# Spline graph convolution, then graph attention with normalised feed-forward blocks

A Trainium2 kernel in raw Bass, and a series of changes to it. Each change is traced through the code, then its result is given.

The kernel cuts 100000 nodes into 125 partitions and 50000 edges into five blocks of five chunks, and it works through phases of software-pipelined turns. Pool issues indirect DMAs that gather node rows into the five slots of `ring` and scatter finished rows to `x1_table` and `out`, while the sync queue loads indices and streams node rows. The tensor engine transposes, centres and multiplies, the scalar engine evacuates and applies functions, and the vector engine runs the reductions, segment scans and normalisation. `region1` and `region2` are reused from phase to phase under several names, for example `w0_bd`, `denom` and `rows_out`. Every cross-engine order is an explicit semaphore, with one DMA semaphore per slot for `ring`, `index`, `nodes` and the scatters.

## The inputs

The reference program's inputs, by name, type and shape:

~~~text
x: float32 [100000, 32]
src: int32 [50000]
dst: int32 [50000]
edge_attr_2: float32 [50000, 2]
L0_gnn_weight: float32 [9, 32, 32]
L0_gnn_root_w: float32 [32, 32]
L0_gnn_root_b: float32 [32]
L1_gnn_W_gat: float32 [32, 256]
L1_gnn_att_src: float32 [8, 32]
L1_gnn_att_dst: float32 [8, 32]
L1_gnn_bias_gat: float32 [32]
L1_gnn_w1: float32 [32, 128]
L1_gnn_b1: float32 [128]
L1_gnn_w2: float32 [128, 32]
L1_gnn_b2: float32 [32]
L1_gnn_g1: float32 [32]
L1_gnn_be1: float32 [32]
L1_gnn_g2: float32 [32]
L1_gnn_be2: float32 [32]
~~~

## The kernel

This version passes the check below. Parts that the changes do not touch are left out, as marked.

~~~python
import concourse.bass as bass
from concourse import mybir
from concourse.alu_op_type import AluOpType as ALU
from contextlib import ExitStack
F32 = mybir.dt.float32
I32 = mybir.dt.int32
ACT = mybir.ActivationFunctionType
AX = mybir.AxisListType
N, E, F, H, HID, KS = 100000, 50000, 32, 8, 128, 9
P = 125
TN = N // P
NB, NJ, CE = 5, 5, 16
SE = NJ * CE
TE = NB * SE
NC = NB * NJ
CN = TN // NC
W = CE * F
G = CE // 4
GF = 4 * F
WT = G * P
EPS = 1e-5
SLOPE = 0.2
DMAS = 16 * CE
N_BOOT = 6 * 4 + 2 + 2 + 2 + 4
HALVES = 2 * NJ
UNIT_AT = (0, 1, 3, 4, 6, 7, 9)
UNIT_AT_D = (0, 1, 2)
NU, ND = len(UNIT_AT), len(UNIT_AT_D)
SLOTS = NU + ND
assert NB * SLOTS * CE == TN and SLOTS == 2 * NJ
CREDIT = 4
class Uses:
    def __init__(self, depth=1):
        self.depth, self.base, self.n = depth, 0, 0
    def next(self):
        self.at = self.base + self.n
        self.room = self.at + CREDIT - min(self.n, self.depth - 1)
        bank = self.n % self.depth
        self.n += 1
        return self.at, bank
    def loop(self, b, per):
        self.first = self.base + self.n
        self.base, self.n = self.first + b * per, 0
    def end(self, times, per):
        assert self.n == per, (self.n, per)
        self.base, self.n = self.first + times * per, 0
    def restart(self):
        self.base, self.n = self.base + self.n, 0
DIFF_T = (0, 3, 0, 3, 0)
NORMED = (2, 0)
HE = (0, 3, 4, 0, 3)
B_USES = dict(t=3 * NU + 5 * NJ, c=3 * NU + 4 * NJ, f=4 * NU, n=3 * NU + 2 * NJ)
D_USES = dict(t=2 * NJ + 3 * ND, c=2 * NJ + 3 * ND, f=4 * ND, n=NJ + 3 * ND)
def node_stages(starts, waves, w):
    at = {}
    for stage, lag in (("n3", 2), ("n2", 1), ("n1", 0)):
        for u, start in enumerate(starts):
            if (start + lag) % waves == w:
                at[stage] = (u, start + lag >= waves)
    return at
def turn(h, first=False, last=False):
    at = node_stages(UNIT_AT, HALVES, h)
    for stage, lag in ((("e3", 1), ("e1", 0)) if h % 2 == 0 else (("e4", 1), ("e2", 0))):
        at[stage] = ((h // 2 - lag) % NJ, h // 2 < lag)
    return {stage: (n, back) for stage, (n, back) in at.items() if not (first and back or last and not back)}
def gnn_program(nc, x, src, dst, edge_attr, w0, root_w, root_b, w_gat, att_src, att_dst, bias_gat,
                w1, b1, w2, b2, g1, be1, g2, be2, out):
    x1_table = nc.dram_tensor("x1_table", [N, F], F32, kind="Internal").ap()
    x1_plain = nc.dram_tensor("x1_plain", [P, TN * F], F32, kind="Internal").ap()
    x1_dst = nc.dram_tensor("x1_dst", [NC, P, W], F32, kind="Internal").ap()
    base_dst = nc.dram_tensor("base_dst", [NC, P, W], F32, kind="Internal").ap()
    x_rows = x.rearrange("(p t) f -> p (t f)", p=P)
    x1_rows = x1_table[0:N, :].rearrange("(p t) f -> p (t f)", p=P)
    out_rows = out.rearrange("(p t) f -> p (t f)", p=P)
    edge_slots = lambda a: a.rearrange("(b p s) -> p b s", b=NB, p=P)
    with ExitStack() as ctx:
        sb = lambda name, shape, dt=F32: ctx.enter_context(nc.sbuf_tensor(name, shape, dt))
        ps = lambda name: ctx.enter_context(nc.psum_tensor(name, [128, 512], F32))
        sem = lambda name: ctx.enter_context(nc.semaphore(name))
        region1 = sb("region1", [128, TE * F])
        region2 = sb("region2", [128, TE * F])
        msgs = diff = region1
        beta = region2[:, 0:H * TE]
        self_logit = region2[:, H * TE:2 * H * TE]
        denom = region2[:, 2 * H * TE:3 * H * TE]
        masked = region2[:, 3 * H * TE:4 * H * TE]
        weighted = region2[:, 3 * H * TE:3 * H * TE + 2048]
        flat2 = lambda at, n: region2[:, 2 * H * TE + at * W:2 * H * TE + (at + n) * W].rearrange("p (k w) -> p k w", w=W)
        rows_out, base_out, spare = flat2(0, NJ), flat2(NJ, 2), flat2(NJ + 2, 3)
        basis = region2[:, 0:TE * KS]
        products = region2[:, TE * KS:TE * KS + 2 * KS * GF]
        w0_bd = region2[:, 5904:5904 + KS * GF]
        attr = region1[:, 0:800]
        hats = region1[:, 800:3200]
# ... lines 95 to 97 left out
        row_i = region1[0:1, 6500:6500 + 2 * NB * P].bitcast(I32)
        dst_i = region1[:, 7800:7800 + TE].bitcast(I32)
        dst_f = region1[:, 8200:8200 + TE]
        att = region1[:, 8600:8600 + 2 * H * F].rearrange("p (k c) -> p k c", k=2)
        gat = region1[:, 9200:9200 + H * F]
        ring = sb("ring", [128, NJ, W])
        index = sb("index", [128, NJ, CE], I32)
        index_out = sb("index_out", [128, NJ, CE], I32)
        nodes = sb("nodes", [128, NJ, 2 * W])
        xT = sb("xT", [128, 3, WT]); hT = sb("hT", [128, 5, WT])
        sq = sb("sq", [128, 4, W]); hrow = sb("hrow", [128, 4, W])
        var = sb("var", [128, 5, CE]); std = sb("std", [128, 5, CE]); rstd = sb("rstd", [128, 5, CE])
        hid = sb("hid", [128, 4, WT])
        stage = sb("stage", [128, W])
        ident = sb("ident", [128, 128]); ident_bias = sb("ident_bias", [128, 128]); center = sb("center", [128, GF])
        root_bd = sb("root_bd", [128, GF])
        gat_bd = sb("gat_bd", [128, H * GF])
        base_bd = sb("base_bd", [128, GF])
        att_vec = sb("att_vec", [128, 2 * H])
        att_bd = sb("att_bd", [128, 4, 2 * H]); src_bd = sb("src_bd", [128, 4, H])
# ... lines 118 to 121 left out
        g2_b = sb("g2_b", [128, F]); be2_b = sb("be2_b", [128, F])
        cont = sb("cont", [128, TE]); cont_next = sb("cont_next", [128, TE])
        head = sb("head", [128, TE]); tail = sb("tail", [128, TE])
        degree = sb("degree", [128, TE])
        scatter_to = sb("scatter_to", [128, TE], I32)
        row_cont = sb("row_cont", [33, NB * P]); row_pass = sb("row_pass", [33, NB * P])
        row_pass_back = sb("row_pass_back", [33, NB * P])
        tails = sb("tails", [128, 2 * NB * (F + 1)]); tails_row = sb("tails_row", [33, 1 + P])
        carry_in = sb("carry_in", [33, P]); carry_row = sb("carry_row", [128, P]); carry_last = sb("carry_last", [33, 1])
        carry = sb("carry", [128, 2 * NB * (F + 1)])
        next_i = sb("next_i", [128, NB], I32)
        a_ends, a_in = region2[0:F + 1, 0:1 + 2 * NB * P], region2[0:F + 1, 1280:1280 + NB * P]
        a_carry = region2[0:F + 1, 1920:1920 + NB * P], region2[0:F + 1, 2560:2560 + NB * P]
        flat = nodes[0:H, :, :].rearrange("p j w -> p (j w)")
        s_ends, s_in, s_carry = flat[:, 0:1 + 2 * NB * P], (flat[:, 1280:1280 + NB * P], flat[:, 1920:1920 + NB * P]), \
            (flat[:, 2560:2560 + NB * P], flat[:, 3200:3200 + NB * P])
        T = [ps(f"T{i}") for i in range(2)]
        C = [ps(f"C{i}") for i in range(2)]
        V = [ps(f"V{i}") for i in range(4)]
        VE = [V[0], V[1], C[1], T[1]]
        edges_in = sem("edges_in"); ends_in = sem("ends_in")
        boot_dma = sem("boot_dma"); boot_pool = sem("boot_pool"); boot_dve = sem("boot_dve")
        boot_pe = sem("boot_pe"); boot_act = sem("boot_act")
        ring_dma = [sem(f"ring_dma{j}") for j in range(NJ)]
        index_in = [sem(f"index_in{j}") for j in range(NJ)]
        ring_used = sem("ring_used")
        ring_filled = sem("ring_filled")
        nodes_in = [sem(f"nodes_in{j}") for j in range(NJ)]
        nodes_ready = sem("nodes_ready")
        base_ready = sem("base_ready")
        rows_used = sem("rows_used")
        nodes_out = [sem(f"nodes_out{j}") for j in range(NJ)]
        unit_in = [sem(f"unit_in{k}") for k in range(SLOTS)]
        unit_out = [sem(f"unit_out{k}") for k in range(SLOTS)]
        unit_done = sem("unit_done")
        x1_ready = sem("x1_ready")
        x1_saved = [sem(f"x1_saved{j}") for j in range(NJ)]
        rows_landed = [sem(f"rows_landed{j}") for j in range(NJ)]
        base_saved = [sem(f"base_saved{k}") for k in range(2)]
# ... lines 161 to 174 left out
        block = ctx.enter_context(nc.Block())
        unit = lambda t, k: t[0:P, k, :]
        squares = lambda k: unit(sq, k) if k < 4 else unit(spare, 0)
        normed = lambda k: unit(hrow, k) if k < 4 else unit(spare, 1)
        summed = unit(spare, 2)
        place = lambda k: nodes[0:P, k // 2, k % 2 * W:(k % 2 + 1) * W]
        BOOT = 0
        @block.sync
        def _(sp):
            n = [0]
            def load(to, frm, done=None, **kw):
                sp.dma_start(to, frm, **kw).then_inc(done or boot_dma, 16)
                n[0] += done is None
            def index_load(of, b, j, done):
                if done is not None:
                    sp.wait_ge(ring_dma[j], done)
                rows = of.rearrange("(b p j s) -> b p j s", b=NB, p=P, j=NJ)
                sp.dma_start(index[0:P, j, :], rows[b, :, j, :] if isinstance(b, int) else rows[bass.ds(b, 1), :, j, :]).then_inc(index_in[j], 16)
            for j in range(NJ):
                index_load(src, 0, j, None)
            load(dst_i[0:P, :].rearrange("p (b s) -> p b s", b=NB), edge_slots(dst), edges_in)
            load(attr[0:P, :].rearrange("p (b s) -> p b s", b=NB), edge_attr.rearrange("(b p s) a -> p b (s a)", b=NB, p=P), edges_in)
            for j in range(NJ):
                sp.dma_start(nodes[0:P, j, :], x_rows[:, j * 2 * W:(j + 1) * 2 * W]).then_inc(nodes_in[j], 16)
            sp.wait_ge(boot_dve, 1)
            ends = dst.rearrange("(c s) -> s c", s=SE)
            load(row_i[0:1, 0:NB * P], ends[0:1, :], ends_in, allow_slow_non_contiguous=True)
            load(row_i[0:1, NB * P:2 * NB * P], ends[SE - 1:SE, :], ends_in, allow_slow_non_contiguous=True)
            first = ends[0, :].rearrange("(b p) -> p b", b=NB)
            load(next_i[0:P - 1, :], first[1:P, :], ends_in, allow_slow_non_contiguous=True)
            load(next_i[P - 1:P, 0:NB - 1], first[0:1, 1:NB], ends_in, allow_slow_non_contiguous=True)
            sp.wait_ge(boot_pool, 3)
            for t in range(4):
                q = slice(t * F, (t + 1) * F)
                load(w0_bd[q, :].rearrange("f (k t o) -> f k t o", k=KS, t=4)[:, :, t, :], w0.rearrange("k f o -> f k o"))
                load(root_bd[q, q], root_w)
                load(gat[q, :], w_gat)
                load(w1_q[q, t, :], w1)
                load(cols[q, 1:2], g1.rearrange("(f a) -> f a", a=1))
                load(cols[q, 2:3], be1.rearrange("(f a) -> f a", a=1))
            load(cols[:, 0:1], b1.rearrange("(f a) -> f a", a=1))
            load(w2_c[:, :], w2)
            for k, v in enumerate((att_src, att_dst)):
                load(att[:, k, :], v.rearrange("(a h) f -> a (h f)", a=1).to_broadcast([128, H * F]))
            for k, v in enumerate((g2, be2)):
                load((g2_b, be2_b)[k][0:P, :], v.rearrange("(a f) -> a f", a=1).to_broadcast([P, F]))
            for k, v in enumerate((bias_gat, b2)):
                load(bias_row[0:1, k, 0:F], v.rearrange("(a f) -> a f", a=1))
            load(nodes[P:P + 1, :, :].rearrange("a j (s f) -> a (j s) f", f=F),
                 root_b.rearrange("(a b f) -> a b f", a=1, b=1).to_broadcast([1, NJ * 2 * CE, F]))
            load(ring[P:P + 1, :, :].rearrange("a j (s f) -> a (j s) f", f=F),
                 root_b.rearrange("(a b f) -> a b f", a=1, b=1).to_broadcast([1, NJ * CE, F]))
            assert n[0] == N_BOOT, n[0]
            def a_chunk(b, j, more):
                c = b * NJ + j
                index_load(src if more else dst, b + 1 if more else 0, j, (b + 1) * DMAS)
                sp.wait_ge(nodes_ready, c + 1)
                for to in (x1_rows, x1_plain):
                    sp.dma_start(to[:, bass.ds(c * 2 * W, 2 * W)], nodes[0:P, j, :]).then_inc(nodes_out[j], 16)
                if more:
                    sp.wait_ge(nodes_out[j], (b + 1) * 32)
                    sp.dma_start(nodes[0:P, j, :], x_rows[:, bass.ds((c + NJ) * 2 * W, 2 * W)]).then_inc(nodes_in[j], 16)
            sp.wait_ge(boot_dve, 2)
            with sp.Fori(0, NB - 1) as b:
                for j in range(NJ):
                    a_chunk(b, j, True)
            for j in range(NJ):
                a_chunk(NB - 1, j, False)
            def unit_load(u, k):
                sp.dma_start(place(k), x1_plain[:, bass.ds(u * W, W)]).then_inc(unit_in[k], 16)
            def unit_store(u, k, count):
                sp.wait_ge(unit_done, count)
                sp.dma_start(out_rows[:, bass.ds(u * W, W)], place(k)).then_inc(unit_out[k], 16)
# ... lines 248 to 253 left out
            def b_turn(b, h, at, more):
# ... lines 255 to 264 left out
                if "e2" in at:
                    j = at["e2"][0]
                    sp.wait_ge(x1_ready, b * NJ + j + 1)
                    sp.dma_start(x1_dst[bass.ds(b * NJ + j, 1), :, :].rearrange("a p w -> (a p) w"), unit(rows_out, j)).then_inc(x1_saved[j], 16)
                if "e4" in at:
                    j, back = at["e4"]
# ... lines 271 to 278 left out
            for h in range(HALVES):
                b_turn(NB - 1, h, turn(h), False)
            for h in range(2):
                b_turn(NB, h, turn(h, last=True), False)
            def d_turn(b, w, more):
                if more:
# ... lines 285 to 295 left out
            for w in range(NJ):
                d_turn(NB - 1, w, False)
            def e_load(c, j):
                sp.dma_start(nodes[0:P, j, 0:W], x1_dst[bass.ds(c, 1), :, :].rearrange("a p w -> (a p) w")).then_inc(nodes_in[j], 16)
                sp.dma_start(nodes[0:P, j, W:2 * W], base_dst[bass.ds(c, 1), :, :].rearrange("a p w -> (a p) w")).then_inc(nodes_in[j], 16)
# ... lines 301 to 313 left out
            for j in range(NJ):
                sp.wait_ge(ring_dma[j], 4 * NB * DMAS)
        @block.gpsimd
        def _(pool):
            pool.memset(ident[:, :], 0.0).then_inc(boot_pe, 1)
            pool.memset(w0_bd[:, :], 0.0).then_inc(boot_pool, 1)
            pool.memset(root_bd[:, :], 0.0).then_inc(boot_pool, 1)
            pool.memset(w1_q[:, :, :], 0.0).then_inc(boot_pool, 1)
            pool.wait_ge(boot_pe, 1)
            pool.affine_select(out=ident[:, :], in_=ident[:, :], compare_op=ALU.not_equal, fill=1.0, base=0,
                               pattern=[[-1, 128]], channel_multiplier=1).then_inc(boot_pool, 1)
            pool.wait_ge(boot_pool, 4)
            pool.affine_select(out=ident_bias[:, :], in_=ident[:, :], compare_op=ALU.is_gt, fill=1.0, base=P,
                               pattern=[[0, 128]], channel_multiplier=-1).then_inc(boot_pool, 1)
            pool.iota(scatter_to[:, :], pattern=[[P * SE, NB], [1, SE]], base=N, channel_multiplier=SE).then_inc(boot_pool, 1)
            last_row = pool.to_reg(N - 1)
            def gather(table, j):
                pool.sem_inc(cleared, 1)
                for s in range(CE):
                    pool.indirect_dma_start(
                        out=ring[0:P, j, s * F:(s + 1) * F], out_offset=None, in_=table,
                        in_offset=bass.IndirectOffsetOnAxis(ap=index[0:P, j, s:s + 1], axis=0)).then_inc(ring_dma[j], 16)
            def gather_phase(table, phase, used):
                with pool.Fori(0, NB) as b:
                    for j in range(NJ):
                        pool.wait_ge(index_in[j], 16 * NB * phase + 16 * (b + 1))
                        pool.wait_ge(ring_used, NC * used + b * NJ + j + 1)
                        gather(table, j)
            gather_phase(x[:, :], 0, 0)
            def gather_dst(b, j):
                pool.wait_ge(index_in[j], 16 * NB + 16 * (b + 1))
                pool.wait_ge(ring_used, NC + b * NJ + j + 1)
                gather(x[:, :], j)
            def scatter_x1(c, j):
                pool.wait_ge(x1_ready, c + 1)
                pool.sem_inc(cleared, 1)
                for s in range(CE):
                    pool.indirect_dma_start(
                        out=x1_table[:, :], out_offset=bass.IndirectOffsetOnAxis(ap=index_out[0:P, j, s:s + 1], axis=0),
                        in_=rows_out[0:P, j, s * F:(s + 1) * F], in_offset=None,
                        bounds_check=last_row, oob_is_err=False).then_inc(rows_landed[j], 16)
            for j in range(NJ):
                gather_dst(0, j)
            for j in range(NJ):
                pool.wait_ge(nodes_out[j], NB * 32)
            with pool.Fori(0, NB - 1) as b:
                for j in range(NJ):
                    scatter_x1(b * NJ + j, j)
                    gather_dst(b + 1, j)
            for j in range(NJ):
                scatter_x1((NB - 1) * NJ + j, j)
            for j in range(NJ):
                pool.wait_ge(rows_landed[j], NB * DMAS)
            gather_phase(x1_table[0:N, :], 2, 2)
            for k in range(SLOTS):
                pool.wait_ge(unit_out[k], 16 * NB)
            with pool.Fori(0, NB) as b:
                for j in range(NJ):
                    pool.wait_ge(ring_filled, b * NJ + j + 1)
                    pool.sem_inc(cleared, 1)
                    for s in range(CE):
                        pool.indirect_dma_start(
                            out=out[:, :], out_offset=bass.IndirectOffsetOnAxis(ap=index_out[0:P, j, s:s + 1], axis=0),
                            in_=ring[0:P, j, s * F:(s + 1) * F], in_offset=None,
                            bounds_check=last_row, oob_is_err=False).then_inc(ring_dma[j], 16)
        @block.tensor
        def _(pe):
            tq, cq, vq, fq = Uses(2), Uses(2), Uses(4), Uses(4)
            mm = nc.tensor.matmul
            pe.sem_inc(ring_used, NJ)
            def transpose(rows, then=None):
                at, bank = tq.next()
                pe.wait_ge(t_done, tq.room)
                for g in range(G):
                    i = nc.tensor.transpose(T[bank][:, g * P:(g + 1) * P], rows[:, g * GF:(g + 1) * GF], ident[0:P, 0:P])
                    i.then_inc(t_ready, 1) if g == G - 1 else None
                return at
            def product(cols_T, right, n=GF, bias=None, plus=None, t_at=None, frees=None):
                at, bank = cq.next()
                pe.wait_ge(c_done, cq.room)
                if t_at is not None:
                    pe.wait_ge(t_done, t_at + 1 + CREDIT)
# ... lines 396 to 408 left out
            for m in range(2):
                for q, (lo, hi) in enumerate(((0, 4 * P), (4 * P, NB * P))):
                    to = V[1][0:33, m * 128:m * 128 + P] if q else V[2 * m][0:33, 0:4 * P]
                    mm(to, ones[0:1, 0:33], row_s[0:1, m * NB * P + lo:m * NB * P + hi],
                       start=True, stop=True).then_inc(boot_pe, 1)
            pe.wait_ge(boot_dma, 16 * N_BOOT)
            nc.tensor.transpose(V[3][:, 256:256 + GF], root_bd[:, :], ident[:, :]).then_inc(boot_pe, 1)
            pe.wait_ge(t_done, CREDIT)
            def hidden(nT, quarters=range(4)):
                for t in quarters:
                    at, bank = fq.next()
                    pe.wait_ge(f_done, fq.room)
                    mm(V[4 - fq.depth + bank][:, 0:WT], w1_q[:, t, :], nT, start=True, stop=True).then_inc(f_ready, 1)
            def back_product(nT):
# ... lines 423 to 425 left out
                for g in range(G):
                    mm(C[bank][0:P, g * GF:(g + 1) * GF], nT[:, g * P:(g + 1) * P], center[:, :], start=False, stop=True, skip_group_check=True)
                for t in range(4):
                    pe.wait_ge(f_done, fq.at - 3 + t + 1 + CREDIT)
                    for g in range(G):
                        i = mm(C[bank][0:P, (4 * g + t) * F:(4 * g + t + 1) * F], hid[:, t, g * P:(g + 1) * P], w2_c[:, :],
                               start=False, stop=True, skip_group_check=True)
                i.then_inc(c_ready, 1)
            def to_T(cols_T, right, t_at, bias=None, plus=None):
# ... lines 435 to 441 left out
                for g in range(G):
                    i = mm(T[bank][0:P, g * GF:(g + 1) * GF], cols_T[:, g * P:(g + 1) * P], right, start=False, stop=True, skip_group_check=True)
                i.then_inc(t_ready, 1)
            def values(j, g, pieces):
                for q in pieces:
                    at, bank = vq.next()
                    pe.wait_ge(v_done, vq.room)
                    mm(V[bank][0:P, 0:3 * GF], hT[:, HE[j], g * P:(g + 1) * P], w0_bd[:, q * 3 * GF:(q + 1) * 3 * GF],
                       start=True, stop=True).then_inc(v_ready, 1)
            st_t, st = {}, {}
            def a_wave(jx, jh, jv, b):
                h, old = {}, st_t.get("h0")
                def rows_T(k):
                    if jh is not None:
                        pe.wait_ge(c_done, st[k] + 1 + CREDIT)
                        h[k] = transpose(unit(hrow, k))
                def center_rows(k):
                    if jx is not None:
                        if k == 0:
                            pe.wait_ge(ring_dma[jx], (b + 1) * DMAS)
                        if k == 1:
                            pe.wait_ge(nodes_in[jx], (b + 1) * 16)
                        t = transpose(unit(ring, jx) if k == 0 else nodes[0:P, jx, (k - 1) * W:k * W])
                        return t
                def centred(k, t):
                    if jx is not None:
                        st[k] = product(xT[:, k, :], center[:, :], t_at=t, frees=ring_used if k == 0 else None)
                def dense(k):
                    if jh is not None:
                        to_T(hT[:, k, :], root_bd[:, :], h[k], plus=nodes[0:P + 1, jh, (k - 1) * W:k * W])
                def weigh(g, *pieces):
                    if jv is not None:
                        if g == 0 and pieces[0] == 0:
                            pe.wait_ge(t_done, old + 1 + CREDIT)
                        values(jv, g, pieces)
# ... lines 477 to 492 left out
                if jh is not None:
                    st_t["h0"] = h[0]
            def a_block(b, first, last=False):
                for w in range(2 if last else NJ):
                    if first and w == 1:
                        pe.wait_ge(boot_dve, 4)
                    a_wave(None if last else w, None if first and w == 0 or last and w == 1 else (w - 1) % NJ,
                           None if first and w < 2 else (w - 2) % NJ, b)
# ... lines 501 to 526 left out
            def b_turn(b, at):
# ... lines 528 to 546 left out
                if "e1" in at:
                    j = at["e1"][0]
                    pe.wait_ge(ring_dma[j], (NB + b + 1) * DMAS)
                    t["e1"] = transpose(unit(ring, j))
                if "e2" in at:
# ... lines 552 to 584 left out
            for h in range(2):
                b_turn(NB, turn(h, last=True))
            def d_turn(b, w, first=False, last=False):
                at = {} if last else node_stages(UNIT_AT_D, NJ, w)
                t = {}
# ... lines 590 to 603 left out
                if not last:
                    pe.wait_ge(ring_dma[w], (2 * NB + b + 1) * DMAS)
                    t["d1"] = transpose(unit(ring, w))
                if not first:
# ... lines 608 to 650 left out
            def x_rows(j, c):
                pe.wait_ge(stage_ready, c + 1)
                st["x"] = transpose(stage[0:P, :])
            def x_values(j, g):
                if g == 0:
                    pe.wait_ge(t_done, st["x"] + 1 + CREDIT)
                for q in range(2):
                    at, bank = vq.next()
                    pe.wait_ge(v_done, vq.room)
                    mm(VE[bank][0:P, :], hT[:, DIFF_T[j], g * P:(g + 1) * P], gat_bd[:, q * 512:(q + 1) * 512],
                       start=True, stop=True).then_inc(v_ready, 1)
# ... lines 662 to 705 left out
        def _(act):
# ... lines 707 to 710 left out
            def evac(to, rows=128, width=WT, func=ACT.Copy, **kw):
                at, bank = tq.next()
                act.wait_ge(t_ready, at + 1)
                nc.scalar.activation(to, T[bank][0:rows, 0:width], func, **kw).then_inc(t_done, 1)
            def square(k, rows=None):
                if rows is None:
                    at, bank = cq.next()
                    act.wait_ge(c_ready, at + 1)
                    rows = C[bank][0:P, :]
                nc.scalar.activation(squares(k), rows, ACT.Square).then_inc(sq_ready, 1)
            def root(k):
                at, _ = nq.next()
                act.wait_ge(var_ready, at + 1)
                nc.scalar.activation(unit(std, k), unit(var, k), ACT.Sqrt, scale=1.0 / F, bias=cols[0:P, 3:4]).then_inc(std_ready, 1)
            def hidden(quarters=range(4)):
                for t in quarters:
                    at, bank = fq.next()
                    act.wait_ge(f_ready, at + 1)
                    nc.scalar.activation(hid[:, t, :], V[4 - fq.depth + bank][:, 0:WT], ACT.Relu, bias=cols[:, 0:1]).then_inc(f_done, 1)
            def affine():
                evac(xT[:, 2, :], func=ACT.Identity, scale=cols[:, 1:2], bias=cols[:, 2:3])
            def a_wave(jx, jh):
# ... lines 733 to 741 left out
                if x: root(1); evac(xT[:, 2, :]); square(2)
            def a_block(first, last=False):
                for w in range(2 if last else NJ):
                    a_wave(None if last else w, None if first and w == 0 or last and w == 1 else (w - 1) % NJ)
# ... lines 746 to 794 left out
            for h in range(2):
                b_turn(NB, turn(h, last=True))
            def d_turn(w, first=False, last=False):
                at = {} if last else node_stages(UNIT_AT_D, NJ, w)
                if "n3" in at: affine()
# ... lines 800 to 823 left out
            for m in range(2):
                if m == 1:
                    for k in range(2):
                        half = beta[0:P, k * H * TE // 2:(k + 1) * H * TE // 2]
                        act.wait_ge(exp_in, k + 1)
                        nc.scalar.activation(half, half, ACT.Exp).then_inc(exp_ready, 1)
# ... lines 830 to 835 left out
            def x_stage(c):
                nc.scalar.activation(stage[0:P, :], diff[0:P, bass.ds(c * W, W)], ACT.Copy).then_inc(stage_ready, 1)
# ... lines 838 to 861 left out
            tq.restart(); cq.restart(); fq.restart()
            with act.Fori(0, NB - 1) as b:
                tq.loop(b, 2 * NJ + 2); cq.loop(b, NJ); fq.loop(b, 4 * NJ); nq.loop(b, 2 * NJ)
                e_block(b + 1, b)
                tq.end(NB - 1, 2 * NJ + 2); cq.end(NB - 1, NJ); fq.end(NB - 1, 4 * NJ); nq.end(NB - 1, 2 * NJ)
            e_block(None, NB - 1)
        @block.vector
        def _(dve):
            v = nc.vector
            steps = Uses()
            R = NB * P
            tq, cq, vq, nq, rq = Uses(2), Uses(2), Uses(4), Uses(), Uses(2)
            slots = lambda a: a.rearrange("p (s f) -> p s f", f=F)
            wide = lambda a: a.unsqueeze(2).to_broadcast([P, CE, F])
            def step(i):
                at, _ = steps.next()
                i.then_inc(dve_step, 1)
                dve.wait_ge(dve_step, at + 1)
            dve.sem_inc(c_done, CREDIT)
            dve.sem_inc(v_done, CREDIT)
            dve.sem_inc(msgs_done, CREDIT)
            v.memset(cols[:, 3:4], EPS)
            v.memset(bias_row[:, :, :], 0.0)
            v.memset(next_i[:, :], -1).then_inc(boot_dve, 1)
            for a, value in ((ones, 1.0), (gat_bd, 0.0), (center, 0.0), (att_bd, 0.0), (src_bd, 0.0),
                             (cont, 0.0), (cont_next, 0.0), (row_cont, 0.0), (row_pass, 0.0),
                             (row_pass_back, 0.0), (tails_row, 0.0), (carry_last, 0.0), (tails, 0.0), (carry_row, 0.0)):
                i = v.memset(a[:, :] if len(a.shape) == 2 else a[:, :, :], value)
            step(i)
            for t in range(4):
                q = slice(t * F, (t + 1) * F)
                i = v.memset(center[q, q], 1.0 / F)
            step(i)
            dve.wait_ge(boot_pool, 6)
            step(v.tensor_tensor(center[:, :], ident[:, :], center[:, :], ALU.subtract))
            dve.wait_ge(ends_in, 64)
            v.tensor_copy(row_s, row_i[0:1, :]).then_inc(boot_dve, 1)
            dve.wait_ge(edges_in, 32)
            u = attr[0:P, :]
            hat = hats[0:P, :].rearrange("p (k t a) -> p a k t", a=2, k=3)
            of = lambda k: hats[0:P, k * 2 * TE:(k + 1) * 2 * TE]
            step(v.tensor_scalar(u, u, 1.0, 0.0, ALU.min, ALU.max))
            v.tensor_scalar(of(0), u, -2.0, 1.0, ALU.mult, ALU.add)
# ... lines 905 to 909 left out
            step(v.tensor_scalar(of(1), of(1), -2.0, 1.0, ALU.mult, ALU.add))
            for k in range(KS):
                i = v.tensor_tensor(basis[0:P, :].rearrange("p (g k t) -> p g k t", k=KS, t=4)[:, :, k, :],
                                    hat[:, 0, k // 3, :].rearrange("p (g t) -> p g t", t=4),
                                    hat[:, 1, k % 3, :].rearrange("p (g t) -> p g t", t=4), ALU.mult)
# ... lines 915 to 920 left out
            v.tensor_tensor(blocks(cont_next)[:, :, 0:SE - 1], *same, ALU.is_equal)
            v.tensor_tensor(blocks(head), d, d[:, :, 0:1].to_broadcast([P, NB, SE]), ALU.is_equal)
            v.tensor_tensor(blocks(tail), d, d[:, :, SE - 1:SE].to_broadcast([P, NB, SE]), ALU.is_equal)
            nxt, on, past = hrow[0:P, 0, 0:NB], hrow[0:P, 1, 0:TE], hrow[0:P, 2, 0:TE]
            v.tensor_copy(nxt, next_i[0:P, :])
            step(v.tensor_copy(past, scatter_to[0:P, :]))
# ... lines 927 to 940 left out
            v.tensor_tensor(row_pass_back[:, 0:R - 1], row_cont[:, 1:R], whole[:, 1:R], ALU.mult)
            dve.wait_ge(boot_dma, 16 * N_BOOT)
            dve.wait_ge(boot_pe, 6)
            step(v.tensor_copy(root_bd[:, :], V[3][:, 256:256 + GF]))
            dve.sem_inc(boot_dve, 2)
            def spread(k):
                at, _ = nq.next()
                dve.wait_ge(sq_ready, at + 1)
                v.tensor_reduce(unit(var, k), slots(squares(k)), AX.X, ALU.add).then_inc(var_ready, 1)
                return at
            def scale_of(k, at):
                dve.wait_ge(std_ready, at + 1)
                step(v.reciprocal(unit(rstd, k), unit(std, k)))
            def bank_ready():
                at, bank = cq.next()
                dve.wait_ge(c_ready, at + 1)
                return at, C[bank][0:P, :]
            def relu_rows(k, at):
                _, rows = bank_ready()
                scale_of(k, at)
                v.scalar_tensor_tensor(out=slots(normed(k)), in0=slots(rows), scalar=0.0, in1=wide(unit(rstd, k)),
                                       op0=ALU.max, op1=ALU.mult).then_inc(c_done, 1)
            def rows_over_std(k, at):
                at_c, rows = bank_ready()
                scale_of(k, at)
                v.tensor_tensor(slots(unit(hrow, k)), slots(rows), wide(unit(rstd, k)), ALU.mult).then_inc(c_done, 1)
                return at_c
            def scan_block(rows, b):
                here = bass.ds(b * SE, SE)
                feature = rows[0:P, :].rearrange("p (t f) -> p t f", f=F)
                dve.wait_ge(msgs_done, rq.at + 1 + CREDIT)
                for f in range(F):
                    i = v.tensor_tensor_scan(feature[:, here, f], cont[0:P, here], feature[:, here, f], 0.0, ALU.mult, ALU.add)
                step(i)
                return feature
            def total_block(b):
                here = slice(b * SE, (b + 1) * SE)
                feature = msgs[0:P, :].rearrange("p (t f) -> p t f", f=F)[:, here, :]
                on = cont_next[0:P, here]
                step(v.scalar_tensor_tensor(out=feature, in0=on.unsqueeze(2).to_broadcast([P, SE, F]), scalar=-1.0, in1=feature,
                                            op0=ALU.add, op1=ALU.mult))
                for f in range(F):
                    i = v.tensor_tensor_scan(feature[:, ::-1, f], on[:, ::-1], feature[:, ::-1, f], 0.0, ALU.mult, ALU.add)
                step(i)
            def make_weights():
# ... lines 986 to 996 left out
                step(v.tensor_scalar(mean, mean, 1.0 / F, None, ALU.mult))
                step(v.tensor_tensor(heads(tmp), heads(gat[:, :]), mean.unsqueeze(2).to_broadcast([128, H, F]), ALU.subtract))
                for t in range(4):
                    q = slice(t * F, (t + 1) * F)
# ... lines 1001 to 1017 left out
            def a_wave(x, cv):
# ... lines 1019 to 1031 left out
                def sum_of():
                    g, at = pending.pop(0)
                    dve.wait_ge(v_done, at + 1 + CREDIT)
                    v.tensor_reduce(msgs[0:P, bass.ds(cv * W + g * GF, GF)],
                                    products[0:P, (g % 2) * KS * GF:(g % 2 + 1) * KS * GF].rearrange("p (k c) -> p c k", k=KS),
                                    AX.X, ALU.add).then_inc(msgs_done, 1)
# ... lines 1038 to 1048 left out
                if back: sum_of()
            def a_block(b, first, last=False):
                for w in range(2 if last else NJ):
                    a_wave(not last, None if first and w < 2 else b * NJ + w - 2)
                    if first and w == 0:
                        make_weights()
                    if w == 1 and not first:
                        scan_block(msgs, b - 1)
                    if (w == 3 or last and w == 1) and not first:
                        total_block(b - 1)
# ... lines 1059 to 1094 left out
            def finish_rows(x1_part, to, at, signal):
                at_c = rows_over_std(3, at)
                v.tensor_tensor(slots(x1_part), slots(x1_part), be2_b[0:P, :].unsqueeze(1).to_broadcast([P, CE, F]), ALU.add)
                dve.wait_ge(c_done, at_c + 1 + CREDIT)
                step(v.tensor_tensor(slots(unit(hrow, 3)), slots(unit(hrow, 3)), g2_b[0:P, :].unsqueeze(1).to_broadcast([P, CE, F]), ALU.mult))
                v.tensor_tensor(to, x1_part, unit(hrow, 3), ALU.add).then_inc(signal, 1)
# ... lines 1101 to 1110 left out
            def logits_src(c):
                now = bass.ds(c * CE, CE)
                v.tensor_tensor(diff[0:P, bass.ds(c * W, W)], unit(hrow, 0), diff[0:P, bass.ds(c * W, W)], ALU.subtract)
                _, rows = bank_ready()
                bt = heads_of(beta)[:, :, now]
                v.tensor_tensor(bt, rows[:, 0:H * CE].rearrange("p (s h) -> p h s", h=H), bt, ALU.add).then_inc(c_done, 1)
                dve.wait_ge(c_done, cq.at + 1 + CREDIT)
                step(v.scalar_tensor_tensor(out=bt, in0=bt, scalar=SLOPE, in1=bt, op0=ALU.mult, op1=ALU.max))
                step(v.tensor_tensor(bt, bt, heads_of(self_logit)[:, :, now], ALU.subtract))
            st = {}
            def aggregate(b, c):
                here, rows = bass.ds(c * CE, CE), msgs[0:P, bass.ds(c * W, W)]
                for d, ends in enumerate((head, tail)):
                    step(v.tensor_tensor(slots(summed), carry[0:P, bass.ds((d * NB + b) * (F + 1), F)].unsqueeze(1).to_broadcast([P, CE, F]),
                                         wide(ends[0:P, here]), ALU.mult))
                    step(v.tensor_tensor(rows, rows, summed, ALU.add))
                step(v.tensor_tensor(slots(rows), slots(rows), wide(degree[0:P, here]), ALU.mult))
            def b_turn(b, at):
# ... lines 1129 to 1147 left out
                if "e2" in at:
# ... lines 1149 to 1152 left out
                    _, rows = bank_ready()
                    v.tensor_tensor(unit(rows_out, j), rows, msgs[0:P, bass.ds(c * W, W)], ALU.add).then_inc(c_done, 1)
                    v.tensor_copy(index_out[0:P, j, :], scatter_to[0:P, bass.ds(c * CE, CE)]).then_inc(x1_ready, 1)
                if "n1" in at: relu_rows(1, spread(1))
            cq.restart()
# ... lines 1158 to 1161 left out
            STEPS = 4 * NU + NJ * (1 + 5 + 1 + 2)
# ... lines 1163 to 1167 left out
            for h in range(2):
                b_turn(NB, turn(h, last=True))
            def d_turn(b, w, first=False, last=False):
                at = {} if last else node_stages(UNIT_AT_D, NJ, w)
                norm = {}
# ... lines 1173 to 1197 left out
            with dve.Fori(0, NB - 1) as b:
                D_STEPS = 3 * NJ + 1 + 4 * ND
# ... lines 1200 to 1208 left out
            def to_segments(a):
                for h in range(H):
                    own = heads_of(a)[:, h, ::-1]
                    i = v.tensor_tensor_scan(own, cont_next[0:P, ::-1], own, 0.0, ALU.mult, ALU.max)
                step(i)
# ... lines 1214 to 1273 left out
            def x_sum(c, pending):
                g, at = pending.pop(0)
                dve.wait_ge(v_done, at + 1 + CREDIT)
                v.tensor_reduce(diff[0:P, bass.ds(c * W + g * GF, GF)],
                                weighted[0:P, (g % 2) * H * GF:(g % 2 + 1) * H * GF].rearrange("p (h c) -> p c h", h=H),
                                AX.X, ALU.add).then_inc(msgs_done, 1)
            def e_block(x_block, y_block):
# ... lines 1281 to 1291 left out
                def y_norm(j):
                    scale_of(2, spreads["sum"])
                    v.tensor_tensor(slots(unit(hrow, NORMED[j % 2])), slots(unit(hrow, 1)), wide(unit(rstd, 2)), ALU.mult).then_inc(row_ready, 1)
                def y_finish(j):
                    dve.wait_ge(ring_dma[j], (3 * NB + y_block) * DMAS)
                    c = y_block * NJ + j
                    v.tensor_copy(index_out[0:P, j, :], scatter_to[0:P, bass.ds(c * CE, CE)])
                    finish_rows(nodes[0:P, j, 0:W], ring[0:P, j, :], spreads["ff"], ring_filled)
                    dve.wait_ge(ring_filled, c + 1)
                    dve.sem_inc(rows_used, 1)
# ... lines 1302 to 1337 left out
            with dve.Fori(0, NB - 1) as b:
                STEPS = 3 + 5 * NJ
# ... lines 1340 to 1344 left out
_INS = ["x", "src", "dst", "edge_attr_2", "L0_gnn_weight", "L0_gnn_root_w", "L0_gnn_root_b", "L1_gnn_W_gat",
        "L1_gnn_att_src", "L1_gnn_att_dst", "L1_gnn_bias_gat", "L1_gnn_w1", "L1_gnn_b1", "L1_gnn_w2", "L1_gnn_b2",
        "L1_gnn_g1", "L1_gnn_be1", "L1_gnn_g2", "L1_gnn_be2"]
def kernel(**inputs):
# ... lines 1349 to 1353 left out
    for name in _INS:
        a = np.ascontiguousarray(inputs[name])
        arrays[f"in_{name}"] = a
        args.append(nc.dram_tensor(f"in_{name}", a.shape, mybir.dt.from_np(a.dtype), kind="ExternalInput").ap())
    out = nc.dram_tensor("out_rows", (N, F), F32, kind="ExternalOutput").ap()
# ... lines 1359 to 1362 left out
~~~

## The check

Each version is built for the chip and then run in the instruction-level simulator with its race detector on. The run must end, and the outputs must be finite and agree with the reference within bounds. A version can fail by a data race (a PSUM bank conflict among them), a semaphore race, a deadlock, NaN or inf, wrong values, a read of memory that it has not written, or a refusal by the build. The simulator fills memory that was never written with NaN and refuses most reads of bytes that still belong to an earlier tile.

## Change 1, to the kernel above

~~~diff
--- before.py
+++ after.py
@@ -21,7 +21,7 @@
 EPS = 1e-5
 SLOPE = 0.2
 DMAS = 16 * CE
-N_BOOT = 6 * 4 + 2 + 2 + 2 + 4
+N_BOOT = 6 * 4 + 2 + 2 + 2 + 3
 HALVES = 2 * NJ
 UNIT_AT = (0, 1, 3, 4, 6, 7, 9)
 UNIT_AT_D = (0, 1, 2)
@@ -29,6 +29,7 @@
 SLOTS = NU + ND
 assert NB * SLOTS * CE == TN and SLOTS == 2 * NJ
 CREDIT = 4
+ROWS = 128
 class Uses:
     def __init__(self, depth=1):
         self.depth, self.base, self.n = depth, 0, 0
@@ -139,6 +140,7 @@
         C = [ps(f"C{i}") for i in range(2)]
         V = [ps(f"V{i}") for i in range(4)]
         VE = [V[0], V[1], C[1], T[1]]
+        index_set = sem("index_set"); root_b_in = sem("root_b_in")
         edges_in = sem("edges_in"); ends_in = sem("ends_in")
         boot_dma = sem("boot_dma"); boot_pool = sem("boot_pool"); boot_dve = sem("boot_dve")
         boot_pe = sem("boot_pe"); boot_act = sem("boot_act")
@@ -190,6 +192,9 @@
                     sp.wait_ge(ring_dma[j], done)
                 rows = of.rearrange("(b p j s) -> b p j s", b=NB, p=P, j=NJ)
                 sp.dma_start(index[0:P, j, :], rows[b, :, j, :] if isinstance(b, int) else rows[bass.ds(b, 1), :, j, :]).then_inc(index_in[j], 16)
+            sp.dma_start(ring[P:128, :, :].rearrange("a j (s f) -> a (j s) f", f=F),
+                         root_b.rearrange("(a b f) -> a b f", a=1, b=1).to_broadcast([128 - P, NJ * CE, F])).then_inc(root_b_in, 16)
+            sp.wait_ge(index_set, 2)
             for j in range(NJ):
                 index_load(src, 0, j, None)
             load(dst_i[0:P, :].rearrange("p (b s) -> p b s", b=NB), edge_slots(dst), edges_in)
@@ -222,8 +227,6 @@
                 load(bias_row[0:1, k, 0:F], v.rearrange("(a f) -> a f", a=1))
             load(nodes[P:P + 1, :, :].rearrange("a j (s f) -> a (j s) f", f=F),
                  root_b.rearrange("(a b f) -> a b f", a=1, b=1).to_broadcast([1, NJ * 2 * CE, F]))
-            load(ring[P:P + 1, :, :].rearrange("a j (s f) -> a (j s) f", f=F),
-                 root_b.rearrange("(a b f) -> a b f", a=1, b=1).to_broadcast([1, NJ * CE, F]))
             assert n[0] == N_BOOT, n[0]
             def a_chunk(b, j, more):
                 c = b * NJ + j
@@ -331,14 +334,16 @@
                 pool.sem_inc(cleared, 1)
                 for s in range(CE):
                     pool.indirect_dma_start(
-                        out=ring[0:P, j, s * F:(s + 1) * F], out_offset=None, in_=table,
-                        in_offset=bass.IndirectOffsetOnAxis(ap=index[0:P, j, s:s + 1], axis=0)).then_inc(ring_dma[j], 16)
+                        out=ring[0:ROWS, j, s * F:(s + 1) * F], out_offset=None, in_=table,
+                        in_offset=bass.IndirectOffsetOnAxis(ap=index[0:ROWS, j, s:s + 1], axis=0),
+                        bounds_check=last_row, oob_is_err=False).then_inc(ring_dma[j], 16)
             def gather_phase(table, phase, used):
                 with pool.Fori(0, NB) as b:
                     for j in range(NJ):
                         pool.wait_ge(index_in[j], 16 * NB * phase + 16 * (b + 1))
                         pool.wait_ge(ring_used, NC * used + b * NJ + j + 1)
                         gather(table, j)
+            pool.wait_ge(root_b_in, 16)
             gather_phase(x[:, :], 0, 0)
             def gather_dst(b, j):
                 pool.wait_ge(index_in[j], 16 * NB + 16 * (b + 1))
@@ -356,6 +361,7 @@
                 gather_dst(0, j)
             for j in range(NJ):
                 pool.wait_ge(nodes_out[j], NB * 32)
+            pool.wait_ge(index_set, 2)
             with pool.Fori(0, NB - 1) as b:
                 for j in range(NJ):
                     scatter_x1(b * NJ + j, j)
@@ -373,8 +379,8 @@
                     pool.sem_inc(cleared, 1)
                     for s in range(CE):
                         pool.indirect_dma_start(
-                            out=out[:, :], out_offset=bass.IndirectOffsetOnAxis(ap=index_out[0:P, j, s:s + 1], axis=0),
-                            in_=ring[0:P, j, s * F:(s + 1) * F], in_offset=None,
+                            out=out[:, :], out_offset=bass.IndirectOffsetOnAxis(ap=index_out[0:ROWS, j, s:s + 1], axis=0),
+                            in_=ring[0:ROWS, j, s * F:(s + 1) * F], in_offset=None,
                             bounds_check=last_row, oob_is_err=False).then_inc(ring_dma[j], 16)
         @block.tensor
         def _(pe):
@@ -877,6 +883,9 @@
                 at, _ = steps.next()
                 i.then_inc(dve_step, 1)
                 dve.wait_ge(dve_step, at + 1)
+            v.memset(index[96:128, :, :], N).then_inc(index_set, 1)
+            v.memset(index_out[96:128, :, :], N).then_inc(index_set, 1)
+            v.memset(region2[96:128, 5904 + KS * GF:2 * H * TE + NJ * W], 0.0)
             dve.sem_inc(c_done, CREDIT)
             dve.sem_inc(v_done, CREDIT)
             dve.sem_inc(msgs_done, CREDIT)
~~~

The gathers and the final scatter to `out` now span 128 partitions, with added index rows preset to `N`, a bounds check on the gathers, and an earlier `root_b` load into `ring` under `root_b_in`. Two things are to be checked: whether `ring` row `P` holds `root_b` at every read, and whether the `index` and `index_out` memsets are ordered against every access to those bytes.

`ring[P:128, :, :]` gets `root_b` in partitions 125 to 127 from sync's first DMA, which adds 16 to `root_b_in`. Pool passes `pool.wait_ge(root_b_in, 16)` before its first gather. Index rows 125 to 127 hold `N` = 100000, and `last_row` is 99999 with `oob_is_err=False`, so gathers move nothing there; `finish_rows` is given `ring[0:P, j, :]`. Tensor reads follow waits such as `pe.wait_ge(ring_dma[jx], (b + 1) * DMAS)`, which count those gathers. Row `P` therefore holds `root_b` when read. `N_BOOT` drops with the moved load: 24 + 2 + 2 + 2 + 3 = 33.

The two memsets head the vector queue and take `index_set` to 2. Sync passes `sp.wait_ge(index_set, 2)` before any `index_load`, and `index_in[j]` carries that order to the gathers; loads write only `index[0:P, j, :]`. Vector's copies into `index_out[0:P, j, :]` come after `dve.wait_ge(edges_in, 32)`, whose loads sync issued behind the same wait. Pool waits for `index_set` before its first `index_out` read. Both memsets are ordered, and the final scatter drops its three extra rows.

Verdict: it passes the check.

Result: the version passed the check.

## Change 2, on top of change 1

~~~diff
--- before.py
+++ after.py
@@ -354,8 +354,8 @@
                 pool.sem_inc(cleared, 1)
                 for s in range(CE):
                     pool.indirect_dma_start(
-                        out=x1_table[:, :], out_offset=bass.IndirectOffsetOnAxis(ap=index_out[0:P, j, s:s + 1], axis=0),
-                        in_=rows_out[0:P, j, s * F:(s + 1) * F], in_offset=None,
+                        out=x1_table[:, :], out_offset=bass.IndirectOffsetOnAxis(ap=index_out[0:ROWS, j, s:s + 1], axis=0),
+                        in_=rows_out[0:ROWS, j, s * F:(s + 1) * F], in_offset=None,
                         bounds_check=last_row, oob_is_err=False).then_inc(rows_landed[j], 16)
             for j in range(NJ):
                 gather_dst(0, j)
~~~

The scatter in `scatter_x1` now takes 128 partitions of `index_out` and `rows_out` instead of `P`. Two things are to be checked: whether every column of `rows_out` in partitions 125 to 127 has been written, in order, before the scatter reads it, and whether `index_out` holds `N` in those partitions at each scatter, so that `bounds_check` keeps them out of `x1_table`.

`rows_out` is columns 6400 to 8959 of `region2`. `w0_bd` covers 5904 to 7055 over 128 partitions, through `pool.memset(w0_bd[:, :], 0.0)` and the `w0` loads counted in `boot_dma`. The vector memset of `region2[96:128, 5904 + KS * GF:2 * H * TE + NJ * W]` runs from 7056 to 8959, so partitions 125 to 127 have no gap. Pool's `pool.wait_ge(boot_pool, 4)` covers its own memset. `scatter_x1` waits for `x1_ready`, which vector raises in `"e2"`, after `dve.wait_ge(boot_dma, 16 * N_BOOT)` and after its memset; the Trainium skill's page "PSUM — Partial Sum Buffer" calls that queue strict FIFO. Every byte is written before the read.

`v.memset(index_out[96:128, :, :], N)` puts 100000 in partitions 125 to 127, and the copies in `"e2"` write `index_out[0:P, j, :]`, partitions 0 to 124. Pool passes `pool.wait_ge(index_set, 2)` before the loop, so both memsets are done. `last_row` is 99999 and `oob_is_err=False`, so the three rows never reach `x1_table`. Each DMA still adds 16, giving `NB * DMAS` = 1280 per slot.

Verdict: it passes the check.

Result: the version passed the check.

## Change 3, on top of change 2

~~~diff
--- before.py
+++ after.py
@@ -361,7 +361,6 @@
                 gather_dst(0, j)
             for j in range(NJ):
                 pool.wait_ge(nodes_out[j], NB * 32)
-            pool.wait_ge(index_set, 2)
             with pool.Fori(0, NB - 1) as b:
                 for j in range(NJ):
                     scatter_x1(b * NJ + j, j)
~~~

The Pool queue no longer waits for `index_set` to reach 2 before its loop of `scatter_x1` and `gather_dst`. Two things are to be checked: whether `index_in` or `x1_ready` already orders the memset of `index_out[96:128]` before the scatter's read of it, and whether the sync queue's own wait on `index_set` covers both memsets.

`v.memset(index_out[96:128, :, :], N)` adds 1 to `index_set`. Before the loop of `scatter_x1`, Pool has run `gather_phase(x[:, :], 0, 0)`, whose first wait is for `index_in[0]` at 16 * NB * 0 + 16 * 1 = 16. That value comes from `index_load(src, 0, j, None)`, which sync issues behind `sp.wait_ge(index_set, 2)`. The path memset, `index_set`, sync, index DMA, `index_in`, Pool is complete before Pool's first scatter. `x1_ready` gives a second path: vector raises it with the `tensor_copy` into `index_out[0:P, j, :]`, which stands after the memset in the same queue. The scatter's read is ordered without the removed line.

`index_set` has two increments of 1, one on the memset of `index[96:128, :, :]` and one on that of `index_out[96:128, :, :]`. A value of 2 needs both, whichever ends first, so sync's wait covers both. The wait stands ahead of all five first index loads, and it keeps an engine ordered after both increments when the program ends.

Verdict: it passes the check.

Result: the version passed the check.

## Change 4, to the kernel above

This one passes the check and is taken as given; a later change starts from it.

~~~diff
--- before.py
+++ after.py
@@ -139,6 +139,7 @@
         C = [ps(f"C{i}") for i in range(2)]
         V = [ps(f"V{i}") for i in range(4)]
         VE = [V[0], V[1], C[1], T[1]]
+        index_set = sem("index_set")
         edges_in = sem("edges_in"); ends_in = sem("ends_in")
         boot_dma = sem("boot_dma"); boot_pool = sem("boot_pool"); boot_dve = sem("boot_dve")
         boot_pe = sem("boot_pe"); boot_act = sem("boot_act")
~~~

## Change 5, on top of change 2

~~~diff
--- before.py
+++ after.py
@@ -885,7 +885,6 @@
                 dve.wait_ge(dve_step, at + 1)
             v.memset(index[96:128, :, :], N).then_inc(index_set, 1)
             v.memset(index_out[96:128, :, :], N).then_inc(index_set, 1)
-            v.memset(region2[96:128, 5904 + KS * GF:2 * H * TE + NJ * W], 0.0)
             dve.sem_inc(c_done, CREDIT)
             dve.sem_inc(v_done, CREDIT)
             dve.sem_inc(msgs_done, CREDIT)
~~~

The start-up memset that zeroes `region2[96:128]` from the end of `w0_bd` to the end of `rows_out` is removed. Two things are to be checked: whether skipped rows named by `index_out` still reach only written source bytes, and whether another instruction writes `rows_out` partitions 125 to 127 past `w0_bd` before `scatter_x1` reads all 128 partitions.

`scatter_x1` reads `in_=rows_out[0:ROWS, j, s * F:(s + 1) * F]`, so its source operand names all 128 partitions. Partitions 125 to 127 of `index_out` hold `N` = 100000 against `last_row` = 99999; that suppresses the write to `x1_table`, but the source operand still contains those rows. Under the check their bytes have to be written.

`rows_out` is columns 6400 to 8959 of `region2`. `"e2"` writes `unit(rows_out, j)`, which is partitions 0 to 124. `pool.memset(w0_bd[:, :], 0.0)` reaches all 128 partitions, but only columns 5904 to 7055. The removed memset supplied partitions 96 to 127 of columns 7056 to 8959.

In the first trip, slot `j` = 0 reads 6400 to 6911, all inside `w0_bd`. Slot `j` = 1 starts at 6912; `s` = 0 to 3 end at 7039. `s` = 4 reads 7040 to 7071, where the last 16 columns of partitions 125 to 127 were never written. That read of `region2` is partly uninitialised. The rule that is broken is the check's rule on unwritten memory; the bounds check still keeps those rows out of `x1_table`.

Verdict: it reads memory that it has not written, or goes out of bounds.

Result: the version read memory that it had not written, or went out of bounds.

~~~text
RuntimeError: Attempt to read data for sbuf tensor region2 (id: 7) accessed memory that's partially uninitialized
~~~

## Change 6, on top of change 4

~~~diff
--- before.py
+++ after.py
@@ -29,6 +29,7 @@
 SLOTS = NU + ND
 assert NB * SLOTS * CE == TN and SLOTS == 2 * NJ
 CREDIT = 4
+ROWS = 128
 class Uses:
     def __init__(self, depth=1):
         self.depth, self.base, self.n = depth, 0, 0
@@ -332,8 +333,9 @@
                 pool.sem_inc(cleared, 1)
                 for s in range(CE):
                     pool.indirect_dma_start(
-                        out=ring[0:P, j, s * F:(s + 1) * F], out_offset=None, in_=table,
-                        in_offset=bass.IndirectOffsetOnAxis(ap=index[0:P, j, s:s + 1], axis=0)).then_inc(ring_dma[j], 16)
+                        out=ring[0:ROWS, j, s * F:(s + 1) * F], out_offset=None, in_=table,
+                        in_offset=bass.IndirectOffsetOnAxis(ap=index[0:ROWS, j, s:s + 1], axis=0),
+                        bounds_check=last_row, oob_is_err=False).then_inc(ring_dma[j], 16)
             def gather_phase(table, phase, used):
                 with pool.Fori(0, NB) as b:
                     for j in range(NJ):
@@ -350,8 +352,8 @@
                 pool.sem_inc(cleared, 1)
                 for s in range(CE):
                     pool.indirect_dma_start(
-                        out=x1_table[:, :], out_offset=bass.IndirectOffsetOnAxis(ap=index_out[0:P, j, s:s + 1], axis=0),
-                        in_=rows_out[0:P, j, s * F:(s + 1) * F], in_offset=None,
+                        out=x1_table[:, :], out_offset=bass.IndirectOffsetOnAxis(ap=index_out[0:ROWS, j, s:s + 1], axis=0),
+                        in_=rows_out[0:ROWS, j, s * F:(s + 1) * F], in_offset=None,
                         bounds_check=last_row, oob_is_err=False).then_inc(rows_landed[j], 16)
             for j in range(NJ):
                 gather_dst(0, j)
@@ -878,6 +880,8 @@
                 at, _ = steps.next()
                 i.then_inc(dve_step, 1)
                 dve.wait_ge(dve_step, at + 1)
+            v.memset(index[96:128, :, :], N).then_inc(index_set, 1)
+            v.memset(index_out[96:128, :, :], N).then_inc(index_set, 1)
             dve.sem_inc(c_done, CREDIT)
             dve.sem_inc(v_done, CREDIT)
             dve.sem_inc(msgs_done, CREDIT)
~~~

The gathers and `scatter_x1` now span 128 partitions, with a bounds check on the gathers and memsets of `N` into `index[96:128]` and `index_out[96:128]` that increment `index_set`. Two things are to be checked: whether the `index` memset is ordered before `index_load` and the gathers, and whether `rows_out` partitions 125 to 127 are fully written before `scatter_x1` reads them.

`index_load(src, 0, j, None)` opens the sync queue; with `done` equal to None it waits on nothing and writes `index[0:P, j, :]`, partitions 0 to 124. `v.memset(index[96:128, :, :], N)` opens the vector queue, also with no wait before it, and writes partitions 96 to 127 of all five slots. Partitions 96 to 124 are written by both. The memset increments `index_set`, but sync has no wait on it, and vector has none on `index_in`. If a load lands first, the memset replaces 29 partitions of source indices with 100000, and the gathers skip those rows. This is an unordered pair of writes to `index`.

`w0_bd` fills 128 partitions only up to column 7055 of `region2`, and `"e2"` writes `unit(rows_out, j)`, partitions 0 to 124. `scatter_x1` reads partitions 125 to 127 up to column 8959, a second fault. A third is the gathers' reach into `ring` row `P`, unordered against sync's `root_b` load. Gathers wait for `index_in` and scatters for `x1_ready`, so the clash on `index`, at the head of both queues, is met first.

Verdict: it fails with a data race.

Result: the version failed with a data race.

~~~text
RaceCondition: Single-core race (core 0)
WRITE(index) without proper synchronization with prior op WRITE(index) that updates index_in0 to 16, but this WRITE only waited on index_in0 >= 0. The prior op is SDMA packets on HWDGE queue of SP (qSPDynamicHW) engines 0,1,2,3,4 (#0 on engine 0).
Prior Instruction I-52 :  SP DMACopy out=[dt.int32@index_set:[[80, 125], [1, 16]]] in=[dt.int32@in_src_set:[[80, 125], [1, 16]]] queue=qSPDynamicHW mode=Copy oob_is_err=True cce_op=AluOpType.bypass single_packet=False ant_dge_precooked=True  update:S[index_in0]+=16
Current Instruction I-8314 : DVE Memset out=[dt.int32@index_set+7680:[[80, 32], [1, 80]]] mode=Const constant=100000  update:S[index_set]++1
~~~
